# A change to a kernel

A Trainium2 kernel in raw Bass. Each change is traced through the code before it is run; then its result is given, and at the end why.

## The inputs

The reference program's inputs, by name, type and shape:

~~~text
L0_attn_hidden: float32 [16, 256, 128]
L0_attn_W_ctrl: float32 [128, 864]
L0_attn_b_ctrl: float32 [864]
L0_attn_W_block: float32 [64, 2, 2]
L0_attn_qconv_w: float32 [128, 4]
L0_attn_kconv_w: float32 [128, 4]
L0_attn_vconv_w: float32 [128, 4]
L0_attn_rms_m_w: float32 [8]
L0_attn_rms_v_w: float32 [128]
L0_attn_W_out: float32 [256, 128]
L0_attn_b_out: float32 [128]
L0_ffn_w_gate: float32 [352, 128]
L0_ffn_w_up: float32 [352, 128]
L0_ffn_w_down: float32 [128, 352]
~~~

## The kernel

This version passes the check below. Parts that the changes do not touch are left out, as marked.

~~~python
import concourse.bass as bass
from concourse import mybir
from contextlib import ExitStack
NB, NT, D = 16, 256, 128
NH, HD = 16, 8
F = 352
TAPS = 4
CT = 32
NC = NT // CT
NM = CT // 2
NTOK = NB * CT
NG = NTOK // 128
QB = 16
HH = 8
LO = D // HH
NZ = 6
# ... lines 17 to 19 left out
def build(nc, hidden, wcols, bcols, conv_rows, conv_cols, wblk, wffn_gate, wffn_up, wffn_down,
          wout, rmsm_col, rmsv_col, b_og, b_out, out, zscr, abscr, rscr):
# ... lines 22 to 24 left out
    with ExitStack() as ctx:
# ... lines 26 to 57 left out
        PQ = sb("PQ", [128, 2, NM, 128])
# ... lines 59 to 83 left out
        XNT = [sb(f"XNT{p}", [128, NB, CT]) for p in range(2)]
        Z = sb("Z", [128, NZ, NTOK])
# ... lines 86 to 90 left out
        LB = [sb(f"LB{p}", [128, LO, NZ, CT]) for p in range(2)]
        ABL = [sb(f"ABL{p}", [128, 4, CT]) for p in range(2)]
        SQ = sb("SQ", [128, LO, 2 * CT])
        ss, sr = sb("ss", [128, 2, 2 * CT]), sb("sr", [128, 2, 2 * CT])
        QK = [sb(f"QK{p}", [128, LO, 2, CT]) for p in range(2)]
        PR = sb("PR", [128, 2, LO, NM])
        CQ = sb("CQ", [128, 2, 2, NM])
        BC = [sb(f"BC{p}", [128, 2, 2, NM]) for p in range(2)]
        GA = [sb(f"GA{p}", [128, 2, NM]) for p in range(2)]
        A1B0 = sb("A1B0", [128, 2, NM])
        T1, T2 = sb("T1", [128, LO, NM]), sb("T2", [128, LO, NM])
        KH = [sb(f"KH{p}", [128, NM, 2, LO]) for p in range(2)]
        S = sb("S", [128, 2 * NM + 1, 2, HD, HD])
        MP = sb("MP", [128, 2, LO, HD])
        PD = sb("PD", [128, 2, 2, HD])
        DT = [sb(f"DT{p}", [128, NM, 2, LO]) for p in range(2)]
        OP = sb("OP", [128, 2, 128])
        OS = sb("OS", [128, 128])
        VP = sb("VP", [128, LO, 3])
        R = sb("R", [128, 2, NM, LO])
        TD = sb("TD", [128, NM, LO])
        RS = SQ[:, :, :].rearrange("q l t -> q (l t)")[:, 0:2 * NM * LO]
        rm, rq = sb("rm", [128, 64]), sb("rq", [128, 64])
        RO = [sb(f"RO{p}", [128, LO, CT]) for p in range(2)]
        VH = [sb(f"VH{p}", [128, HH, 3, CT]) for p in range(2)]
        PJ = [bank("PJ0"), bank("PJ1")]
        XT_B, GATE_B, UP_B, HT_B, M_B, V_B = (bank(n) for n in ("XT_B", "GATE_B", "UP_B", "HT_B", "M_B", "V_B"))
        R_B = XT_B
        VV = HT_B[:, 400:400 + NG]
        w_in, wf_in, cst, cv, cvd, cact, cact_d, wt_tr, wt_ev = (sem(n) for n in (
            "weights_loaded", "ffn_weights_loaded", "consts_set", "weights_ready", "weights_scaled", "weights_rounded", "setup_steps",
            "wt_transposed", "wt_copied"))
        x_in, xr_in, z_st, ro_st, oc_in, out_st = (sem(n) for n in (
            "x_loaded", "residual_loaded", "z_stored", "reads_stored", "outs_loaded", "out_stored"))
        lb_in = two("relaid_loaded")
        names = ("ln_stats ln_aggr ln_std ln_rstd xn_ready pj_done pj_evac f_evac n_ready f_ready sc_ready "
                 "rc_done sq_ready ss_ready st_ready ri_ready prepb cq_ready prod pred delta outer osum state gs "
                 "vprod vec reads rd_red rsq rms_sum rms_sd rms_inv vsq fin_m fin_v vsd vinv v2 sm outsum out_ready "
                 "qxd qxp xq_tr xqt gu sg hmul qhd qhp ht_tr ht dn gl gg og gt").split()
        s = {n: sem(n) for n in names}
        block = ctx.enter_context(nc.Block())
        def num(ch):
            return 2 * ch[0] + ch[1]
        def move(ch, d):
            return ch[0] + (ch[1] + d) // 2, (ch[1] + d) % 2
        def past(value):
            return not isinstance(value, int) or value > 0
# ... lines 138 to 144 stand in the diff
            for c in (0, 1):
                body((0, c), c)
            with eng.Fori(1, NC // 2 - 1) as i:
                body((i, 0), None)
                body((i, 1), None)
            for c in (NC - 2, NC - 1):
                body((c // 2, c % 2), c)
            after()
        def has(c, d):
            return c is None or 0 <= c + d < NC
        def bcast(ap, axis, n):
            shape = list(ap.shape)
            shape.insert(axis, n)
            return ap.unsqueeze(axis).broadcast_to(shape)
        hid_g = hidden.rearrange("(g l) t d -> l t g d", l=4)
        out_g = out.rearrange("(g l) t d -> l t g d", l=4)
        @block.sync
        def _(sp):
            def load_residual(ch):
                steps = steps_of(sp, ch)
                (n_out_ready,) = counts(sp, num(ch) + 1)
# ... lines 166 to 186 stand in the diff
                if past(n_vec):
# ... lines 188 to 195 stand in the diff
                (k, p), c = ch, num(ch)
                n_reads, n_vec, n_oc_in = counts(sp, 6 * c + 6, CT * c + CT, 32 * c)
                sp.wait_ge(s["reads"], n_reads)
                sp.wait_ge(s["vec"], n_vec)
                if past(n_oc_in):
                    sp.wait_ge(oc_in, n_oc_in)
                sp.dma_start(rscr[p, 0].rearrange("q l t -> q (l t)"), RO[p][:, :, :].rearrange("q l t -> q (l t)"))\
                    .then_inc(ro_st, 16)
                sp.dma_start(rscr[p, 1].rearrange("q (g e) t -> q g e t", e=2), VH[p][:, :, 0:2, :]).then_inc(ro_st, 16)
                n_ro_st, n_fin_v, n_vsq = counts(sp, 32 * c + 32, c, c)
                sp.wait_ge(ro_st, n_ro_st)
                if past(n_fin_v):
                    sp.wait_ge(s["fin_v"], n_fin_v)
                if past(n_vsq):
                    sp.wait_ge(s["vsq"], n_vsq)
                for n in range(2):
                    sp.dma_start(OC[:, n, :].rearrange("c (b t) -> c b t", t=CT),
                                 rscr[p, n].rearrange("(b h) l t -> (h l) b t", h=HH)).then_inc(oc_in, 16)
            def before():
                for dst, src in ((w_all[:, :], wcols), (b_all[:, :], bcols),
                                 (setup[:, 0:QKV * TAPS * 128], conv_rows.partition_broadcast(128)),
                                 (conv_col[:, :, :].rearrange("q n j -> q (n j)"), conv_cols),
                                 (blk[:, :, :].rearrange("q f e -> q (f e)"), wblk),
                                 (w_o[:, :, :], wout.rearrange("(n q) d -> q n d", q=128)),
                                 (rms_cols[:, 0:1], rmsm_col), (rms_cols[:, 1:2], rmsv_col),
                                 (bog_row[:, :], b_og), (bout_row[:, :], b_out)):
                    sp.dma_start(dst, src).then_inc(w_in, 16)
                sp.wait_ge(cst, 1)
                for n, w in enumerate((wffn_gate, wffn_up)):
                    for t in range(3):
                        r = min(128, F - 128 * t)
# ... lines 227 to 241 stand in the diff
                    store_z(move(ch, 2))
            def after():
                last = (NC // 2 - 1, 1)
                load_residual((NC // 2 - 1, 0))
                relay_reads(last)
                load_residual(last)
            run_chunks(sp, before, body, after)
        @block.gpsimd
        def _(pool):
            g = nc.gpsimd
            def quant_scaled(src, xh, rs, blocks, semaphore, value):
                return g.tensor_tensor(xh.rearrange("q (n b) -> q n b", b=QB), src.rearrange("q (n b) -> q n b", b=QB),
                                       bcast(rs, 2, QB), MUL).then_inc(semaphore, 1)
            def quant_round(xh, xm, sc, dsem, dval, psem, base, n):
                pool.wait_ge(dsem, dval)
                g.tensor_tensor(xh, xh, xm, ADD).then_inc(psem, 1)
                pool.wait_ge(psem, base + 2)
                g.tensor_tensor(xh, xh, xm, SUB).then_inc(psem, 1)
                pool.wait_ge(psem, base + 3)
            def x_scaled(ch):
                c, p = num(ch), ch[1]
                pool.wait_ge(s["qxd"], 6 * c + 4)
                if past(c):
                    pool.wait_ge(s["xq_tr"], c)
                quant_scaled(XN[p][:, :, :].rearrange("q g d -> q (g d)"), XH[:, :], xq_s[:, 3, :], 32, s["qxp"], 0)
            def x_round(ch):
                c = num(ch)
# ... lines 269 to 271 left out
            def h_scaled(ch):
                c = num(ch)
                pool.wait_ge(s["qhd"], 6 * c + 4)
                if past(NG * c):
                    pool.wait_ge(s["ht_tr"], NG * c)
                quant_scaled(HID[:, :], HH_[:, :], h_s[:, 3, :], 88, s["qhp"], 0)
# ... lines 278 to 292 left out
            def prepb_norm(ch):
# ... lines 294 to 296 left out
                if past(NM * (c - 1)):
                    pool.wait_ge(s["state"], NM * (c - 1))
                if past(6 * (c - 2) + 4):
                    pool.wait_ge(s["reads"], 6 * (c - 2) + 4)
                lb = LB[p][:, :, 0:2, :].rearrange("q (h i) n t -> q h i (n t)", i=HD)
# ... lines 302 to 309 left out
            def prepb_pair(ch):
# ... lines 311 to 322 left out
                v0, v1 = even(LB[p], 0, 2), odd(LB[p], 0, 2)
# ... lines 324 to 336 left out
            def state_slot(p, m):
                return 2 * NM if (p == 0 and m == 0) else NM * p + m
# ... lines 339 to 344 left out
            def reads_odd(ch):
                c, p = num(ch), ch[1]
                pool.wait_ge(s["state"], NM * c + NM)
                if past(2 * c):
                    pool.wait_ge(s["rd_red"], 2 * c)
                reads_times(ch, 1, 0, NM, NM * p + 1)
            def reads_even(ch):
                c, p = num(ch), ch[1]
                reads_times(ch, 0, 0, 1, state_slot(p, 0))
                reads_times(ch, 0, 1, NM, NM * p + 1)
                g.tensor_tensor(TD[:, :, :].rearrange("q m (h j) -> q m h j", j=HD),
                                DT[p][:, :, 0, :].rearrange("q m (h j) -> q m h j", j=HD),
                                bcast(BC[p][:, 1].rearrange("q h m -> q m h"), 3, HD), MUL).then_inc(s["reads"], 1)
            def reads_norm(ch):
                (k, p), c = ch, num(ch)
                pool.wait_ge(s["rms_inv"], c + 1)
                if past(32 * c):
                    pool.wait_ge(ro_st, 32 * c)
                for x in range(2):
                    g.tensor_tensor(RO[p][:, :, x:CT:2].rearrange("q (h j) m -> q m h j", j=HD),
                                    R[:, x].rearrange("q m (h j) -> q m h j", j=HD),
                                    bcast(rq[:, x * 32:x * 32 + 32].rearrange("q (m h) -> q m h", h=2), 3, HD),
                                    MUL).then_inc(s["reads"], 1)
            def angle_rest(ch):
                c = num(ch)
                pool.wait_ge(s["n_ready"], c + 1)
                if past(c):
                    pool.wait_ge(s["sc_ready"], c)
                g.tensor_tensor(YA[:, :], YA[:, :], YN[:, :], SUB).then_inc(s["f_ready"], 1)
# ... lines 374 to 381 stand in the diff
                pool.wait_ge(s["gl"], c + 1)
                pool.wait_ge(s["gt"], c + 1)
                if past(c):
                    pool.wait_ge(s["outsum"], c)
                g.tensor_tensor(GG[:, :], GL[:, :], GT[p][:, :], MUL).then_inc(s["gg"], 1)
            def finish(ch):
                (k, p), c = ch, num(ch)
                pool.wait_ge(s["sm"], c + 2)
                pool.wait_ge(s["gg"], c + 1)
                pool.wait_ge(xr_in, 64 * c + 64)
                g.tensor_tensor(SM[:, :], SM[:, :], GG[:, :], MUL).then_inc(s["outsum"], 1)
                pool.wait_ge(s["outsum"], c + 1)
                g.tensor_tensor(SM[:, :], SM[:, :], XR[:, :, :].rearrange("q g d -> q (g d)"), ADD)\
                    .then_inc(s["out_ready"], 1)
            def before():
                g.memset(wq_src[:, 0:768], 0.0).then_inc(cst, 1)
                g.memset(ident[:, :], 0.0).then_inc(cst, 1)
                g.memset(ones_row[:, :], 1.0).then_inc(cst, 1)
                g.memset(ones_col[:, :], 1.0).then_inc(cst, 1)
                g.memset(eps[:, 0:1], 1e-5).then_inc(cst, 1)
                g.memset(eps[:, 1:2], 1e-12).then_inc(cst, 1)
                g.memset(eps[:, 2:3], 1e-6).then_inc(cst, 1)
                g.memset(S[:, 2 * NM:2 * NM + 1], 0.0).then_inc(cst, 1)
                for p in range(2):
                    g.memset(VH[p][:, :, 2:3, :], 1.0).then_inc(cst, 1)
                g.memset(VH[1][:, :, 0:2, CT - 1:CT], 0.0).then_inc(cst, 1)
                for buffer, free in ((SM, out_st), (V2, s["sm"]), (XR[:, :, :].rearrange("q g d -> q (g d)"), s["out_ready"])):
# ... lines 409 to 414 left out
                                bcast(wq_s[:, 3, :], 2, QB), MUL).then_inc(cact, 1)
                pool.wait_ge(cvd, 6)
                g.tensor_tensor(wq_h[:, :], wq_h[:, :], wq_m[:, :], ADD).then_inc(cact, 1)
                pool.wait_ge(cact, 2)
                g.tensor_tensor(wq_h[:, :], wq_h[:, :], wq_m[:, :], SUB).then_inc(cact, 1)
                pool.wait_ge(cact, 3)
                g.tensor_tensor(wq_src[:, :].rearrange("q (n b) -> q n b", b=QB), wq_h[:, :].rearrange("q (n b) -> q n b", b=QB),
                                bcast(wq_s[:, 1, :], 2, QB), MUL).then_inc(cact, 1)
                angle_rest((0, 0))
                ret_cand((0, 0))
                prepb_norm((0, 0))
                prepb_pair((0, 0))
            def body(ch, c):
                nxt, nxt2, prv, prv2 = move(ch, 1), move(ch, 2), move(ch, -1), move(ch, -2)
                if c == 0:
                    angle_rest(nxt)
                x_scaled(ch)
                if has(c, -1):
                    reads_odd(prv)
                x_round(ch)
                if c == 0:
                    ret_cand(nxt)
                if has(c, -2):
                    finish(prv2)
                if has(c, -1):
                    reads_even(prv)
                if has(c, 2):
# ... lines 442 to 450 stand in the diff
                if has(c, 2):
                    ret_cand(nxt2)
                h_round(ch)
            def after():
                last = (NC // 2 - 1, 1)
                reads_odd(last)
                reads_even(last)
                finish((NC // 2 - 1, 0))
                reads_norm(last)
                gates(last)
                finish(last)
            run_chunks(pool, before, body, after)
        @block.scalar
        def _(act):
            a = nc.scalar
            def load_x(ch):
                steps = steps_of(act, ch)
                (n_xn_ready,) = counts(act, NG * num(ch))
                if past(n_xn_ready):
                    act.wait_ge(s["xn_ready"], n_xn_ready)
                for l in range(4):
                    act.dma_start(X[l * CT:(l + 1) * CT, :, :], hid_g[l, steps, :, :]).then_inc(x_in, 16)
            def ln_sqrt(ch):
                c, p = num(ch), ch[1]
                act.wait_ge(s["ln_aggr"], NG * c + NG)
                a.activation(ln_sd[p][:, :, 0], ln_mv[p][:, :, 1], ACT.Sqrt, bias=eps[:, 0:1]).then_inc(s["ln_std"], 1)
            def ln_normal(ch):
                (k, p), c = ch, num(ch)
                act.wait_ge(s["ln_rstd"], 2 * c + 2)
                if past(4 * (c - 2) + 1):
                    act.wait_ge(s["qxp"], 4 * (c - 2) + 1)
                if past(10 * (c - 2) + 1):
                    act.wait_ge(s["pj_done"], 10 * (c - 2) + 1)
                for t in range(NG):
                    a.activation(XN[p][:, t, :], X[:, t, :], ACT.Identity, bias=ln_sd[p][:, t, 2:3],
                                 scale=ln_sd[p][:, t, 1:2]).then_inc(s["xn_ready"], 1)
            def copy_xnt(ch):
                (k, p), c = ch, num(ch)
                if past(c - 1):
                    act.wait_ge(s["og"], c - 1)
                act.wait_ge(s["pj_done"], 10 * c + 1)
                a.activation(XNT[p][:, :, :], PJ[0][:, :].rearrange("q (b t) -> q b t", t=CT), ACT.Copy)\
                    .then_inc(s["pj_evac"], 1)
            def evac_qkv(ch, n, first=False):
# ... lines 495 to 501 stand in the diff
                if first:
                    t0 = TAPS - 1
                    for t in range(t0):
                        a.activation(dst[:, :, t], src[:, :, t], ACT.Silu, bias=conv_bias[:, n, TAPS - 1 - t:TAPS - t])
                a.activation(dst[:, :, t0:], src[:, :, t0:], ACT.Silu, bias=conv_bias[:, n, 0:1]).then_inc(s["pj_evac"], 1)
            def evac_cand(ch):
                c = num(ch)
                act.wait_ge(s["pj_done"], 10 * c + 3)
                if past(c):
                    act.wait_ge(s["rc_done"], c)
                a.activation(CAND[:, :], PJ[0][:, :], ACT.Silu, bias=b_all[:, 2:3]).then_inc(s["pj_evac"], 1)
            def evac_ang(ch):
                c = num(ch)
                act.wait_ge(s["pj_done"], 10 * c + 2)
                if past(c):
                    act.wait_ge(s["f_ready"], c)
                a.activation(YA[:, :], PJ[1][:, :], ACT.Identity, bias=ang_bias[:, :], scale=1.0 / TWO_PI)\
                    .then_inc(s["pj_evac"], 1)
            def sine(ch):
                c = num(ch)
                act.wait_ge(s["f_ready"], c + 1)
                if past(10 * c):
                    act.wait_ge(s["pj_done"], 10 * c)
                a.activation(YA[:, :], YA[:, :], ACT.Sin, scale=6.283185).then_inc(s["sc_ready"], 1)
            def evac_gates(ch):
                (k, p), c = ch, num(ch)
                act.wait_ge(s["pj_done"], 10 * c + 7)
                if past(2 * c):
                    act.wait_ge(s["f_evac"], 2 * c)
                if past(c):
                    act.wait_ge(s["rc_done"], c)
                a.activation(UPD[:, :], PJ[0][:, :], ACT.Sigmoid, bias=b_all[:, 0:1])
# ... lines 534 to 540 stand in the diff
                act.wait_ge(s["og"], c + 1)
                if past(c - 1):
                    act.wait_ge(s["gg"], c - 1)
# ... lines 544 to 550 stand in the diff
                    act.wait_ge(s["rms_sum"], c - 2)
                a.activation(SQ[:, :, :], LB[p][:, :, 0:2, :].rearrange("q l n t -> q l (n t)"), ACT.Square)\
                    .then_inc(s["sq_ready"], 1)
            def norms_sqrt(ch):
                c = num(ch)
                act.wait_ge(s["ss_ready"], c + 1)
                if past(14 * (c - 1) + 1):
                    act.wait_ge(s["prepb"], 14 * (c - 1) + 1)
                a.activation(sr[:, :, :], ss[:, :, :], ACT.Sqrt, bias=eps[:, 1:2]).then_inc(s["st_ready"], 1)
            def copy_xqt(ch):
                c = num(ch)
                act.wait_ge(s["xq_tr"], c + 1)
                if past(NG * c):
                    act.wait_ge(s["gu"], NG * c)
                a.activation(XQT[:, :], XT_B[:, :], ACT.Copy).then_inc(s["xqt"], 1)
            def silu_gate(ch, t):
                c = num(ch)
                act.wait_ge(s["gu"], NG * c + t + 1)
                if past(NG * c + t - 1):
                    act.wait_ge(s["hmul"], NG * c + t - 1)
                a.activation(SG[t % 2][:, :], GATE_B[:, 0:F], ACT.Silu).then_inc(s["sg"], 1)
            def copy_ht(ch, t):
                c = num(ch)
                act.wait_ge(s["ht_tr"], NG * c + t + 1)
                if past(NG * c + t - 1):
                    act.wait_ge(s["dn"], NG * c + t - 1)
                a.activation(HQT[t % 2][:, 0:2, :], HT_B[:, 0:256].rearrange("q (n d) -> q n d", d=128), ACT.Copy)
# ... lines 578 to 584 left out
            def reads_square(ch):
# ... lines 586 to 589 left out
                act.wait_ge(s["ss_ready"], min(c + 3, NC) if isinstance(c, int) else c + 3)
# ... lines 591 to 601 left out
            def vec_square(ch):
                (k, p), c = ch, num(ch)
                act.wait_ge(oc_in, 32 * c + 32)
                act.wait_ge(s["sm"], c + 1)
                a.activation(VSQ[:, :], OC[:, 1, :], ACT.Square, scale=D ** -0.5).then_inc(s["vsq"], 1)
            def vec_sqrt(ch):
                c = num(ch)
                act.wait_ge(s["fin_v"], c + 1)
                a.activation(v_s[:, 0, :], VV, ACT.Sqrt, bias=eps[:, 2:3]).then_inc(s["vsd"], 1)
            def vec_scale(ch):
                c = num(ch)
                act.wait_ge(s["vinv"], c + 1)
                act.wait_ge(s["sm"], c + 1)
                for t in range(NG):
                    ins = a.activation(V2[:, t * 128:(t + 1) * 128], V_B[:, t * 128:(t + 1) * 128], ACT.Copy,
                                       scale=v_s[:, 1, t:t + 1])
                ins.then_inc(s["v2"], 1)
            def store_out(ch):
                steps = steps_of(act, ch)
                (n_out_ready,) = counts(act, num(ch) + 2)
                act.wait_ge(s["out_ready"], n_out_ready)
                o = SM[:, :].rearrange("q (g d) -> q g d", g=NG)
                for l in range(4):
                    act.dma_start(out_g[l, steps, :, :], o[l * CT:(l + 1) * CT, :, :]).then_inc(out_st, 16)
            def before():
                load_x((0, 0))
                act.wait_ge(cst, 12)
                ln_sqrt((0, 0))
                ln_normal((0, 0))
# ... lines 631 to 636 stand in the diff
                evac_cand((0, 0))
                evac_qkv((0, 0), 0, first=True)
                evac_qkv((0, 0), 1, first=True)
                sine((0, 0))
                evac_qkv((0, 0), 2, first=True)
                evac_gates((0, 0))
                out_gate((0, 0))
                copy_xnt((0, 1))
                evac_ang((0, 1))
                evac_cand((0, 1))
                evac_qkv((0, 1), 0)
                squares((0, 0))
                norms_sqrt((0, 0))
                evac_qkv((0, 1), 1)
                evac_qkv((0, 1), 2)
                for n in range(2):
                    act.wait_ge(wt_tr, n + 1)
                    a.activation(w_gu[:, n, :], (GATE_B, UP_B)[n][:, 0:F], ACT.Copy).then_inc(wt_ev, 1)
                act.wait_ge(wt_tr, 3)
                a.activation(w_dn[:, 0:2, :], XT_B[:, 0:256].rearrange("q (n d) -> q n d", d=128), ACT.Copy)
                a.activation(w_dn[0:F - 256, 2, :], XT_B[0:F - 256, 256:384], ACT.Copy).then_inc(wt_ev, 1)
            def body(ch, c):
                nxt, nxt2, prv, prv2 = move(ch, 1), move(ch, 2), move(ch, -1), move(ch, -2)
# ... lines 660 to 667 stand in the diff
                    ln_sqrt(nxt2)
                    ln_normal(nxt2)
# ... lines 670 to 691 stand in the diff
                if has(c, -1):
                    copy_ht(prv, 1)
                if has(c, 2):
                    evac_qkv(nxt2, 2)
                silu_gate(ch, 3)
                if has(c, -1):
                    copy_ht(prv, 2)
                    copy_ht(prv, 3)
                    silu_down(prv)
                    reads_square(prv)
                if has(c, -2):
                    store_out(prv2)
                if has(c, 2):
                    sine(nxt2)
                if has(c, -1):
                    reads_sqrt(prv)
                if has(c, 2):
                    evac_gates(nxt2)
                if has(c, 1):
                    out_gate(nxt)
            def after():
                last, last2 = (NC // 2 - 1, 1), (NC // 2 - 1, 0)
                vec_square(last2)
                vec_sqrt(last2)
                vec_scale(last2)
                reads_square(last)
                reads_sqrt(last)
# ... lines 719 to 729 left out
        def _(dve):
# ... lines 731 to 781 left out
            def h_mul(ch, t):
                c = num(ch)
                dve.wait_ge(s["sg"], NG * c + t + 1)
                if past(4 * (c - 1) + 1):
                    dve.wait_ge(s["qhp"], 4 * (c - 1) + 1)
                v.tensor_tensor(HID[:, t * F:(t + 1) * F], SG[t % 2][:, :], UP_B[:, 0:F], MUL).then_inc(s["hmul"], 1)
            def sumsq(ch):
                c = num(ch)
                dve.wait_ge(s["sq_ready"], c + 1)
                if past(c):
                    dve.wait_ge(s["st_ready"], c)
                v.tensor_reduce(ss[:, :, :], SQ[:, :, :].rearrange("q (h i) t -> q h t i", i=HD), AX.X, ADD)\
                    .then_inc(s["ss_ready"], 1)
            def inv_norms(ch):
                c = num(ch)
                dve.wait_ge(s["st_ready"], c + 1)
                v.reciprocal(sr[:, :, :], sr[:, :, :]).then_inc(s["ri_ready"], 1)
            def pair_dots(ch):
                c = num(ch)
                dve.wait_ge(s["prepb"], 14 * c + 3)
                if past(14 * (c - 1) + 6):
                    dve.wait_ge(s["prepb"], 14 * (c - 1) + 6)
                v.tensor_reduce(CQ[:, :, :, :].rearrange("q x h m -> q (x h) m"),
                                PR[:, :, :, :].rearrange("q x (h i) m -> q (x h) m i", i=HD), AX.X, ADD)\
                    .then_inc(s["cq_ready"], 1)
            def angle_round(ch):
                c = num(ch)
                dve.wait_ge(s["pj_evac"], 8 * c + 2)
                if past(c):
                    dve.wait_ge(s["f_ready"], c)
                v.tensor_scalar(YN[:, :], YA[:, :], ROUND_INT, ROUND_INT, ADD, SUB).then_inc(s["n_ready"], 1)
            def rotations(ch):
# ... lines 814 to 820 stand in the diff
            def reads_meansq(ch):
                c = num(ch)
                dve.wait_ge(s["rsq"], c + 1)
                if past(c):
                    dve.wait_ge(s["rms_sd"], c)
                v.tensor_reduce(rm[:, :], RS[:, :].rearrange("q (n j) -> q n j", j=HD), AX.X, ADD)\
                    .then_inc(s["rms_sum"], 1)
            def reads_inv(ch):
                c = num(ch)
                dve.wait_ge(s["rms_sd"], c + 1)
                v.reciprocal(rq[:, :], rq[:, :]).then_inc(s["rms_inv"], 1)
            def vec_inv(ch):
                c = num(ch)
                dve.wait_ge(s["vsd"], c + 1)
                v.reciprocal(v_s[:, 1, :], v_s[:, 0, :]).then_inc(s["vinv"], 1)
            def final_sum(ch):
                c = num(ch)
                dve.wait_ge(s["v2"], c + 1)
                dve.wait_ge(s["fin_m"], c + 1)
                dve.wait_ge(out_st, 64 * c + 64)
                v.tensor_tensor(SM[:, :], M_B[:, :], V2[:, :], ADD).then_inc(s["sm"], 1)
            def vec_step(ch, t, part):
                (k, p), c = ch, num(ch)
                n = CT * c + t
                if part == 0:
                    if past(n):
                        dve.wait_ge(s["vec"], n)
                    prev = VH[1 - p][:, :, :, CT - 1] if t == 0 else VH[p][:, :, :, t - 1]
                    v.tensor_tensor(VP[:, :, :].rearrange("q (g e) f -> q g e f", e=2),
                                    LB[p][:, :, 3:6, t].rearrange("q (g e) f -> q g e f", e=2),
# ... lines 851 to 855 left out
            def pair_step(ch, m, fill):
                (k, p), c = ch, num(ch)
                n = NM * c + m
                qk, lb = QK[p], LB[p]
                slot = 2 * NM if (p == 0 and m == 0) else NM * p + m
# ... lines 861 to 886 left out
                if m == NM - 1:
                    if past(7 * (c - 1) + 3):
                        dve.wait_ge(s["reads"], 6 * (c - 1) + 3)
                for hl in range(2):
                    ins = v.scalar_tensor_tensor(S[:, NM * p + m + 1, hl].rearrange("q i j -> q (i j)"),
# ... lines 892 to 923 left out
                ln_aggregate((0, 1))
                ln_inverse((0, 1))
                dve.wait_ge(wf_in, 112)
                quant_scale(wq_src[:, :], wq_s, cvd, 0)
                dve.wait_ge(cact, 1)
                quant_magic(wq_h[:, :], wq_m[:, :], cvd, 0)
                angle_round((0, 0))
                rotations((0, 0))
                sumsq((0, 0))
                inv_norms((0, 0))
                pair_dots((0, 0))
            def body(ch, c):
                (k, p) = ch
                nxt, nxt2, prv, prv2 = move(ch, 1), move(ch, 2), move(ch, -1), move(ch, -2)
                def fill(m):
                    if c == 0:
                        if m == 0:
                            angle_round(nxt)
                        if m == 3:
                            rotations(nxt)
                    if m == 0 and has(c, 2):
                        ln_stats(nxt2)
                        dve.wait_ge(s["ln_stats"], NG * num(nxt2) + NG)
                    if m == 0:
                        x_scale(ch)
                    if has(c, 2):
                        if m == 0:
# ... lines 951 to 977 stand in the diff
                            reads_meansq(prv)
                        if m == 13:
                            reads_inv(prv)
                    if m == 12:
                        h_magic(ch)
                dve.wait_ge(s["prepb"], 14 * num(ch) + 14)
                if past(32 * (num(ch) - 1)):
                    dve.wait_ge(ro_st, 32 * (num(ch) - 1))
                for m in range(NM):
                    pair_step(ch, m, fill)
            def after():
                last, last2 = (NC // 2 - 1, 1), (NC // 2 - 1, 0)
                vec_inv(last2)
                final_sum(last2)
                reads_meansq(last)
                reads_inv(last)
                vec_inv(last)
                final_sum(last)
            run_chunks(dve, before, body, after)
        @block.tensor
        def _(pe):
            mm, tr = nc.tensor.matmul, nc.tensor.transpose
            def turn(c, u):
                if u < 2:
                    if past(2 * c - 1 + u):
                        pe.wait_ge(s["f_evac"], 2 * c - 1 + u)
                else:
                    if past(8 * c + u - 1):
                        pe.wait_ge(s["pj_evac"], 8 * c + u - 1)
# ... lines 1007 to 1014 left out
            def project(ch, u, col, first=False):
                c, p = num(ch), ch[1]
                turn(c, u)
                if u == 1:
                    pe.wait_ge(s["pj_evac"], 8 * c + 1)
# ... lines 1020 to 1047 left out
            def reads_sum(ch, x):
                c = num(ch)
                if isinstance(c, int):
# ... lines 1051 to 1104 left out
            def final(ch):
                (k, p), c = ch, num(ch)
                pe.wait_ge(oc_in, 32 * c + 32)
                pe.wait_ge(s["gt"], min(c + 3, NC) if isinstance(c, int) else c + 3)
# ... lines 1109 to 1143 left out
            def body(ch, c):
                nxt, nxt2, prv, prv2 = move(ch, 1), move(ch, 2), move(ch, -1), move(ch, -2)
                if c == 0:
                    project(nxt, 6, W_UG)
                    project(nxt, 7, W_AB)
                    rotate(nxt)
# ... lines 1150 to 1152 left out
                if has(c, 2):
                    transpose_xn(nxt2)
                transpose_xq(ch)
                if has(c, 2):
                    project(nxt2, *TURNS[0])
                    project(nxt2, *TURNS[1])
                gate_up(ch, 0)
                for t in range(1, NG):
                    if has(c, 2):
                        project(nxt2, *TURNS[1 + t])
# ... lines 1163 to 1170 left out
                if has(c, 2):
                    project(nxt2, *TURNS[5])
                    project(nxt2, *TURNS[6])
                    rotate(nxt2)
                if has(c, 1):
                    out_gate(nxt)
# ... lines 1177 to 1185 left out
def kernel(**inputs):
# ... lines 1187 to 1191 left out
    W, b = np.asarray(inputs[pre + "W_ctrl"]), np.asarray(inputs[pre + "b_ctrl"])
    off = np.cumsum([0, D, D // 2, D, D, D, D, NH, NH, D])
    ug, ang, cand, q, k, v, al, be, og = (slice(off[i], off[i + 1]) for i in range(9))
    ab = np.array([(off[6] + 2 * hh + hl, off[7] + 2 * hh + hl)[n] for hh in range(HH) for n in range(2) for hl in range(2)])
    cols = [W[:, ug], W[:, ang], W[:, ang], W[:, cand], W[:, q], W[:, k], W[:, v], W[:, ab], W[:, og]]
    bab = np.concatenate([b[ab], np.zeros(96, b.dtype)])
    bcol = np.stack([b[ug], np.concatenate([b[ang], b[ang]]), b[cand], b[q], b[k], b[v], bab], axis=1)
    conv = np.stack([np.asarray(inputs[pre + n]) for n in ("qconv_w", "kconv_w", "vconv_w")])
    wb = np.asarray(inputs[pre + "W_block"])
    arrays = {
        "hidden": x,
        "wcols": np.ascontiguousarray(np.concatenate(cols, axis=1)),
        "bcols": np.ascontiguousarray(bcol),
        "conv_rows": np.ascontiguousarray(conv.transpose(0, 2, 1).reshape(-1)),
        "conv_cols": np.ascontiguousarray(conv.transpose(1, 0, 2).reshape(D, -1)),
        "wblk": np.ascontiguousarray(np.concatenate([wb, wb[:, :, ::-1]]).reshape(128, 4)),
        "w_gate": np.ascontiguousarray(inputs["L0_ffn_w_gate"]),
        "w_up": np.ascontiguousarray(inputs["L0_ffn_w_up"]),
        "w_down": np.ascontiguousarray(inputs["L0_ffn_w_down"]),
        "w_out": np.ascontiguousarray(inputs[pre + "W_out"]),
        "rms_m": np.ascontiguousarray(np.tile(np.asarray(inputs[pre + "rms_m_w"]), NH).reshape(D, 1)),
        "rms_v": np.ascontiguousarray(np.asarray(inputs[pre + "rms_v_w"]).reshape(D, 1)),
        "b_og": np.ascontiguousarray(b[og].reshape(1, D)),
        "b_out": np.ascontiguousarray(np.asarray(inputs[pre + "b_out"]).reshape(1, D)),
    }
    nc = bacc.Bacc("TRN2", target_bir_lowering=False, num_devices=1)
# ... lines 1218 to 1224 stand in the diff
    r = run(nc, [{n + "_in": a for n, a in arrays.items()}], core_ids=[0])
    return r.results[0]["out_dram"]
~~~

## The check

Each version is built for the chip and then run in the instruction-level simulator with its race detector on. The run must end, and the outputs must be finite and agree with the reference within bounds. A version can fail by a data race, a semaphore race, a deadlock, NaN or inf, wrong values, a read of memory that it has not written, or a refusal by the build. The simulator fills memory that was never written with NaN and refuses most reads of bytes that still belong to an earlier tile.

## Change 1, to the kernel above

~~~diff
--- before.py
+++ after.py
@@ -138,7 +138,7 @@
         def counts(eng, *values):
             return [x if isinstance(x, int) else eng.snap(eng.to_reg(x)) for x in values]
         def steps_of(eng, ch):
-            start = num(ch) * CT
+            start = num(ch) * CT if isinstance(ch[0], int) else (num(ch) * CT) % NT
             return bass.ds(start if isinstance(start, int) else eng.snap(eng.to_reg(start), min_val=0, max_val=NT - CT), CT)
         def run_chunks(eng, before, body, after):
             before()
@@ -166,21 +166,29 @@
                 sp.wait_ge(s["out_ready"], n_out_ready)
                 for l in range(4):
                     sp.dma_start(XR[l * CT:(l + 1) * CT, :, :], hid_g[l, steps, :, :]).then_inc(xr_in, 16)
+            def store_qkv(ch):
+                (k, p), c = ch, num(ch)
+                n_pj_evac, n_lb_in = counts(sp, 8 * c + 6, 48 * k)
+                sp.wait_ge(s["pj_evac"], n_pj_evac)
+                if past(n_lb_in):
+                    sp.wait_ge(lb_in[p], n_lb_in)
+                sp.dma_start(zscr[p, 0].rearrange("b c n t -> c n b t"),
+                             Z[:, 0:3, :].rearrange("c n (b t) -> c n b t", t=CT)).then_inc(z_st, 16)
             def store_z(ch):
                 (k, p), c = ch, num(ch)
-                n_pj_evac, n_f_evac, n_rc_done, n_lb_in = counts(sp, 8 * c + 8, 2 * c + 2, c + 1, 32 * k)
+                n_pj_evac, n_f_evac, n_rc_done, n_lb_in = counts(sp, 8 * c + 8, 2 * c + 2, c + 1, 48 * k)
                 sp.wait_ge(s["pj_evac"], n_pj_evac)
                 sp.wait_ge(s["f_evac"], n_f_evac)
                 sp.wait_ge(s["rc_done"], n_rc_done)
                 if past(n_lb_in):
                     sp.wait_ge(lb_in[p], n_lb_in)
-                sp.dma_start(zscr[p].rearrange("b c n t -> c n b t"),
-                             Z[:, :, :].rearrange("c n (b t) -> c n b t", t=CT)).then_inc(z_st, 16)
+                sp.dma_start(zscr[p, 1].rearrange("b c n t -> c n b t"),
+                             Z[:, 3:, :].rearrange("c n (b t) -> c n b t", t=CT)).then_inc(z_st, 16)
                 sp.dma_start(abscr[p].rearrange("b c t -> c b t"), AB[:, :].rearrange("c (b t) -> c b t", t=CT))\
                     .then_inc(z_st, 16)
             def load_relaid(ch):
                 (k, p), c = ch, num(ch)
-                n_z_st, n_state, n_vec, n_prepb = counts(sp, 32 * c + 32, NM * (c - 1), CT * (c - 1), 14 * (c - 1))
+                n_z_st, n_state, n_vec, n_prepb = counts(sp, 48 * c + 48, NM * (c - 1), CT * (c - 1), 14 * (c - 1))
                 sp.wait_ge(z_st, n_z_st)
                 if past(n_state):
                     sp.wait_ge(s["state"], n_state)
@@ -188,8 +196,9 @@
                     sp.wait_ge(s["vec"], n_vec)
                 if past(n_prepb):
                     sp.wait_ge(s["prepb"], n_prepb)
-                sp.dma_start(LB[p][:, :, :, :].rearrange("q l n t -> q (l n t)"),
-                             zscr[p].rearrange("b (h l) n t -> (b h) (l n t)", l=LO)).then_inc(lb_in[p], 16)
+                for n in range(2):
+                    sp.dma_start(LB[p][:, :, 3 * n:3 * n + 3, :].rearrange("q l n t -> q l (n t)"),
+                                 zscr[p, n].rearrange("b (h l) n t -> (b h) l (n t)", l=LO)).then_inc(lb_in[p], 16)
                 sp.dma_start(ABL[p][:, :, :].rearrange("q a t -> q (a t)"),
                              abscr[p].rearrange("b (h a) t -> (b h) (a t)", a=4)).then_inc(lb_in[p], 16)
             def relay_reads(ch):
@@ -227,15 +236,19 @@
                         sp.dma_start(wq_src[0:r, (3 * n + t) * 128:(3 * n + t + 1) * 128], w[128 * t:128 * t + r, :])\
                             .then_inc(wf_in, 16)
                 sp.dma_start(wq_src[:, 768:NWQ], wffn_down).then_inc(wf_in, 16)
+                store_qkv((0, 0))
                 store_z((0, 0))
                 load_relaid((0, 0))
             def body(ch, c):
                 if c == 0:
+                    store_qkv((0, 1))
                     store_z((0, 1))
                 if has(c, 1):
                     load_relaid(move(ch, 1))
                 if has(c, -2):
                     load_residual(move(ch, -2))
+                if has(c, 2):
+                    store_qkv(move(ch, 2))
                 if has(c, -1):
                     relay_reads(move(ch, -1))
                 if has(c, 2):
@@ -374,8 +387,8 @@
             def ret_cand(ch):
                 (k, p), c = ch, num(ch)
                 pool.wait_ge(s["pj_evac"], 8 * c + 7)
-                if past(32 * c):
-                    pool.wait_ge(z_st, 32 * c)
+                if past(48 * c):
+                    pool.wait_ge(z_st, 48 * c)
                 g.tensor_tensor(Z[:, 5, :], RET[:, :], CAND[:, :], MUL).then_inc(s["rc_done"], 1)
             def gates(ch):
                 (k, p), c = ch, num(ch)
@@ -442,9 +455,9 @@
                     angle_rest(nxt2)
                 if has(c, 1):
                     prepb_norm(nxt)
-                h_scaled(ch)
                 if has(c, 1):
                     prepb_pair(nxt)
+                h_scaled(ch)
                 if has(c, -1):
                     gates(prv)
                     reads_norm(prv)
@@ -495,7 +508,7 @@
                 (k, p), c = ch, num(ch)
                 act.wait_ge(s["pj_done"], 10 * c + 4 + n)
                 if past(32 * c):
-                    act.wait_ge(z_st, 32 * c)
+                    act.wait_ge(z_st, 48 * c)
                 src = PJ[(1 + n) % 2][:, :].rearrange("q (b t) -> q b t", t=CT)
                 dst = Z[:, n, :].rearrange("q (b t) -> q b t", t=CT)
                 t0 = 0
@@ -534,7 +547,7 @@
                 a.activation(RET[:, :], PJ[0][:, :], ACT.Sigmoid, bias=neg_bug[:, :], scale=-1.0).then_inc(s["pj_evac"], 1)
                 act.wait_ge(s["pj_done"], 10 * c + 8)
                 if past(32 * c):
-                    act.wait_ge(z_st, 32 * c)
+                    act.wait_ge(z_st, 48 * c)
                 a.activation(AB[:, :], PJ[1][0:32, :], ACT.Sigmoid, bias=b_all[0:32, 6:7]).then_inc(s["pj_evac"], 1)
             def out_gate(ch):
                 (k, p), c = ch, num(ch)
@@ -544,7 +557,7 @@
                 a.activation(GT[p][:, :], M_B[:, :], ACT.Sigmoid).then_inc(s["gt"], 1)
             def squares(ch):
                 (k, p), c = ch, num(ch)
-                act.wait_ge(lb_in[p], 32 * k + 32)
+                act.wait_ge(lb_in[p], 48 * k + 48)
                 if past(c):
                     act.wait_ge(s["ss_ready"], c)
                 if past(c - 2):
@@ -631,6 +644,7 @@
                 load_x((0, 1))
                 ln_sqrt((0, 1))
                 ln_normal((0, 1))
+                load_x((1, 0))
                 act.wait_ge(cv, 1)
                 copy_xnt((0, 0))
                 evac_ang((0, 0))
@@ -660,8 +674,6 @@
                 if c == 0:
                     sine(nxt)
                     evac_gates(nxt)
-                if has(c, 2):
-                    load_x(nxt2)
                 if has(c, -2):
                     vec_square(prv2)
                 if has(c, 2):
@@ -670,22 +682,24 @@
                 if has(c, -2):
                     vec_sqrt(prv2)
                     vec_scale(prv2)
+                if has(c, 1):
+                    squares(nxt)
                 if has(c, 2):
                     copy_xnt(nxt2)
                 copy_xqt(ch)
                 if has(c, 2):
                     evac_ang(nxt2)
                     evac_cand(nxt2)
+                if has(c, 3):
+                    load_x(move(ch, 3))
+                if has(c, 1):
+                    norms_sqrt(nxt)
                 silu_gate(ch, 0)
-                if has(c, 1):
-                    squares(nxt)
                 if has(c, 2):
                     evac_qkv(nxt2, 0)
                 silu_gate(ch, 1)
                 if has(c, -1):
                     copy_ht(prv, 0)
-                if has(c, 1):
-                    norms_sqrt(nxt)
                 if has(c, 2):
                     evac_qkv(nxt2, 1)
                 silu_gate(ch, 2)
@@ -814,7 +828,7 @@
                 (k, p), c = ch, num(ch)
                 dve.wait_ge(s["pj_evac"], 8 * c + 7)
                 if past(32 * c):
-                    dve.wait_ge(z_st, 32 * c)
+                    dve.wait_ge(z_st, 48 * c)
                 for f in range(2):
                     dve.wait_ge(s["pj_done"], 10 * c + 9 + f)
                     v.tensor_tensor(Z[:, 3 + f, :], PJ[f][:, :], UPD[:, :], MUL).then_inc(s["f_evac"], 1)
@@ -951,27 +965,27 @@
                             ln_aggregate(nxt2)
                         if m == 1:
                             ln_inverse(nxt2)
-                        if m == 5:
+                        if m == 4:
                             angle_round(nxt2)
                         if m == 14:
                             rotations(nxt2)
-                    if m == 2:
+                    if m == 1:
                         x_magic(ch)
                     if has(c, -2):
                         if m == 2:
                             vec_inv(prv2)
                         if m == 3:
                             final_sum(prv2)
-                    if 5 <= m < 5 + NG:
-                        h_mul(ch, m - 5)
+                    if 6 <= m < 6 + NG:
+                        h_mul(ch, m - 6)
                     if has(c, 1):
-                        if m == 6:
+                        if m == (6 if c == 0 else 3):
                             sumsq(nxt)
-                        if m == 8:
+                        if m == (8 if c == 0 else 5):
                             inv_norms(nxt)
-                    if m == 9:
+                    if m == 10:
                         h_scale(ch)
-                    if m == 10 and has(c, 1):
+                    if m == (10 if c == 0 else 8) and has(c, 1):
                         pair_dots(nxt)
                     if has(c, -1):
                         if m == 11:
@@ -1218,7 +1232,7 @@
     f = mybir.dt.float32
     args = [nc.dram_tensor(n + "_in", a.shape, f, kind="ExternalInput").ap() for n, a in arrays.items()]
     o = nc.dram_tensor("out_dram", (NB, NT, D), f, kind="ExternalOutput").ap()
-    zscr = nc.dram_tensor("z_scratch", (2, NB, D, NZ, CT), f).ap()
+    zscr = nc.dram_tensor("z_scratch", (2, 2, NB, D, NZ // 2, CT), f).ap()
     abscr = nc.dram_tensor("ab_scratch", (2, NB, 32, CT), f).ap()
     rscr = nc.dram_tensor("reads_scratch", (2, 2, 128, LO, CT), f).ap()
     build(nc, *args, o, zscr, abscr, rscr)
~~~

### Trace

**Step 1. The hunks in order.**
- `steps_of`: a start that depends on the loop register becomes `(num(ch) * CT) % NT`.
- `store_qkv` is new: it reads `Z[:, 0:3]`, writes `zscr[p, 0]`, and uses `pj_evac`, `lb_in[p]`, `z_st`.
- `store_z` stores `Z[:, 3:]` to `zscr[p, 1]` and waits `lb_in` at `48 * k`.
- `load_relaid` fills LB in two halves plus ABL, after `z_st` reaches `48c+48`.
- Sync `before`/`body`: a `store_qkv` call precedes each `store_z`, and in the body it precedes `relay_reads`.
- Pool: `ret_cand` waits `48 * c`; `h_scaled` moves behind `prepb_pair`.
- ACT: `z_st` waits at 48c; `squares` waits `48k+48`; `load_x` runs one chunk earlier; `squares(nxt)` moves up; `norms_sqrt(nxt)` moves in front of `silu_gate(ch, 0)`.
- DVE: `rotations` waits 48c; fill positions change for `angle_round`, `x_magic`, `h_mul`, `sumsq`, `inv_norms`, `h_scale`, `pair_dots`.
- `zscr` becomes `(2, 2, NB, D, 3, CT)`.

**Step 2. Counts on `z_st` and `lb_in`.** Each chunk makes three stores: 16 from `store_qkv` and 32 from `store_z`, so 48. Chunk 0 ends at 48, chunk 1 at 96, chunk 7 at 384. `load_relaid(c)` waits 48, 96, ..., 384. Can `store_qkv(c)` help an early pass of a wait at 48c on DVE or Pool? It is issued only after `pj_evac` reaches 8c+6, and ACT's `evac_qkv(c)` had already waited `z_st` 48c, so all earlier stores had landed. The Trainium skill's DMA page warns that an intermediate value says nothing about which bytes landed; here only full totals are waited for. `lb_in[p]` receives three increments of 16 per load, so 48k and 48k+48 match.

**Step 3. Bytes of the split scratch.** In `zscr[p, n]` each channel holds 3*32 = 96 floats. The view `b (h l) n t -> (b h) l (n t)` has h stride 768 and b stride 12288 = 16*768, so b and h merge. The LB side, `[:, :, 3n:3n+3, :]`, has runs of 96 in rows of 192, with the partition in dim 0. Channels 0..2 and 3..5 are both written before `squares` reads 0:2 and `vec_step` reads 3:6. `store_qkv` reads Z channels 0..2 after evacuation number 8c+6, which is `evac_qkv(ch, 2)`. The overwrite of `zscr[p, 0]` follows the load two chunks back through `lb_in[p]`.

**Step 4. `load_x` one chunk earlier.** `before` loads chunks 0, 1, 2, and body c loads c+3. Body 0 loads 3; body 2 loads 5; body 5, still in the Fori with `c` None, loads chunk 8. Its start is 8*32 % 256 = 0, within bounds. It waits `xn_ready` at 4*8 = 32, which `ln_normal(7)` reaches in body 5. X is overwritten with data that no printed line consumes. For chunk c+3 the wait is 4(c+3), already met by `ln_normal(nxt2)` in the same body, so no X bytes are lost. The Trainium skill does not say whether `%` lowers in a register expression; the bounds given to `snap` hold for its values.

**Step 5. Sync order.** Does `store_qkv(c+2)` in front of `relay_reads(c-1)` block ACT? ACT body c uses `oc_in` only for chunk c-2, which is 32(c-1), from sync body c-1. DVE waits `ro_st` 32(c-1), from `relay_reads(c-2)`, also body c-1. No cycle arises there.

**Step 6. `squares(nxt)` in body 0.** It needs `lb_in[1]` at 48, hence `store_z((0,1))`, hence `f_evac` 4, from `rotations(nxt)` at DVE m = 3. DVE fills 0 to 2 need from ACT only `ln_sqrt(nxt2)`, which precedes `squares`. The Pool work on this path, `angle_rest(nxt)` and `x_scaled`, precedes anything that waits on ACT's later instructions. `squares(1)` therefore proceeds after m = 3. SQ shares bytes with RS; in body 0 no reads chunk exists yet, and later `squares(c+1)` waits `rms_sum` c-1, met at m = 11 of body c-1.

**Step 7. `norms_sqrt(nxt)` in body 0.** The new ACT order is `squares(nxt)`, `copy_xnt(nxt2)`, `copy_xqt(ch)`, `evac_ang`, `evac_cand`, `load_x`, `norms_sqrt(nxt)`, `silu_gate(ch, 0)`. `norms_sqrt` for chunk 1 executes `act.wait_ge(s["ss_ready"], c + 1)`, value 2. `ss_ready` is incremented only by `sumsq`: `sumsq((0, 0))` in DVE's `before` gives 1, and `sumsq(nxt)` must give 2.

Where does DVE reach `sumsq(nxt)` in body 0? `if m == (6 if c == 0 else 3)` gives m = 6. Within the same `fill(6)`, the earlier statement is `if 6 <= m < 6 + NG: h_mul(ch, m - 6)`, so `h_mul(ch, 0)` is issued first. It does `dve.wait_ge(s["sg"], NG * c + t + 1)`, which is `sg` >= 1. `sg` is incremented by `silu_gate`, whose first call is `silu_gate(ch, 0)` of body 0, after `norms_sqrt(nxt)` on ACT.

The ring is: ACT holds at `ss_ready` >= 2 in front of `silu_gate(0, 0)`; DVE holds at `sg` >= 1 in front of `sumsq(1)`. The Trainium skill's PSUM page gives ScalarE and VectorE as strict FIFO queues, so neither can pass its wait.

**Step 8. Could an earlier value break the ring?** `before` on ACT has no `silu_gate`, so `sg` is 0. `before` on DVE has one `sumsq`, so `ss_ready` is 1. In the old code `h_mul(ch, 0)` ran at m = 5, and ACT issued `silu_gate` 0 and 1 before `norms_sqrt`, so its release did not depend on `sumsq(nxt)`. For c >= 1 the new `sumsq` sits at m = 3, ahead of `h_mul` at 6, and those trips have no ring; only c == 0 keeps 6. Body 0 is always executed.

**Step 9. Remaining places.** Pool `prepb_pair(nxt)` now precedes `h_scaled(ch)`. It depends on `pair_dots` at m = 8 (10 for c = 0), while `h_scale` is at m = 10. For c = 0, m = 10, `h_scale` comes first in `fill` and `pair_dots` second; the internal waits of `h_scale` are left out. `x_magic` at m = 1 needs `x_scaled(ch)`, which depends on `x_scale` at m = 0. `angle_round(nxt2)` at m = 4 needs `evac_ang(nxt2)`, ahead of `norms_sqrt` on ACT.

**Step 10. Weighing.** The store split, its counts and the prefetch hold on the printed lines. The ring of step 7 is met on every schedule in the first body, before any output is stored. A build refusal over `%` is the only earlier possibility, and a small one. The forecast is that the run stops with ACT waiting on `ss_ready` and DVE waiting on `sg`.

Verdict before the run: it deadlocks (chance of passing: 3 in 100).

### Result

The version deadlocked.

~~~text
DeadlockException: Deadlock detected!
simulate(): machine quiescent with 42 timeline(s) still parked — deadlock:
  core 0 I-1119: parked on SemWait { wait: SyncWait { sync_type: semaphore, id: 130, ant_name: Some("ss_ready"), wait_mode: sem_ge_imm, wait_value: Some(2), wait_reg: None }, receive_overhead_ns: 4 }
  core 0 I-2187: parked on SemWait { wait: SyncWait { sync_type: semaphore, id: 164, ant_name: Some("sg"), wait_mode: sem_ge_imm, wait_value: Some(1), wait_reg: None }, receive_overhead_ns: 7 }
  core 0 I-4964: parked on SemWait { wait: SyncWait { sync_type: semaphore, id: 164, ant_name: Some("sg"), wait_mode: sem_ge_imm, wait_value: Some(1), wait_reg: None }, receive_overhead_ns: 29 }
[cut]
~~~

## Trying a fix

Step 7 found it: `ss_ready` at 2 is `norms_sqrt` for chunk 1 on ACT; `sg` at 1 is `h_mul(ch, 0)` on DVE, and likely also a left-out PE wait. `sumsq(nxt)` must precede `h_mul` but follow `rotations(nxt)` at `m == 3`; slot 5 does both.

~~~diff
--- before.py
+++ after.py
@@ -980,5 +980,5 @@
                         h_mul(ch, m - 6)
                     if has(c, 1):
-                        if m == (6 if c == 0 else 3):
+                        if m == (5 if c == 0 else 3):
                             sumsq(nxt)
                         if m == (8 if c == 0 else 5):
~~~

At m = 5 `sumsq(nxt)` waits only for `squares(nxt)`, which `rotations(nxt)` at m = 3 lets through the stores and the reload. `ss_ready` then reaches 2, `norms_sqrt` passes and `silu_gate` feeds `h_mul` at m = 6. Counts and space stay the same. The risk is a second fault beyond body 0: left-out waits around `prepb_pair` and `h_scaled`, or the wrapped load of chunk 8. The traced counts outweigh it. Chance of passing: 84 in 100.

The patched version passed the check.

The run confirms that slot 5 frees body 0 and that later bodies and the wrapped load pass; the patched version was not run on a chip. The patch cures the fault and gives up only the slot-6 placement in body 0. "waits only for `squares(nxt)`" is false: `sumsq(nxt)` also waits `st_ready` 1, met by `norms_sqrt((0, 0))` in `before`. The PE wait was a guess at left-out lines.

## Why change 1 failed

The deciding rule is that an in-order engine must not hold a wait in front of the work that the other engine needs before it can satisfy that wait. It rests on the code's waits and on the Trainium skill's PSUM page. By that rule a chip would hang too (not run).

Before the change, two `silu_gate` calls ahead of `norms_sqrt(nxt)` protected the order of `h_mul` before `sumsq`.

The trace in hindsight. The forecast of the deadlock was right. Step 7 decided it, and step 8 rightly confined the ring to body 0.

Step 3 is false in "h stride 768" and "16*768": `LO` is 16, so h strides 16*96 = 1536 and b strides 12288 = 8*1536. The merge still holds.

Step 6 is false in "need from ACT only `ln_sqrt(nxt2)`": `angle_round(nxt)` at m = 0 also waits `pj_evac` 8*1+2 = 10. `evac_ang((0, 1))` in `before` supplies it, so the conclusion stands. Its list of the Pool work on this path is also short: `store_z((0, 1))` waits `rc_done` 2, so `x_round(ch)` and `ret_cand(nxt)` lie on the path too. `ret_cand(nxt)` waits `pj_evac` 15, which `evac_gates(nxt)` gives ahead of `squares(nxt)` on ACT, so this does not change the conclusion either.

Step 9 guessed at the left-out body of `prepb_pair` and left the waits of `h_scale` open. The patched version keeps both orders, as well as the `%` in `steps_of`, so those doubts are settled for the build and the simulator.

To carry over. When a wait is moved ahead of other work on one in-order engine, find the instruction that satisfies it on the other engine, and check that neither it nor anything queued before it waits, directly or through a third engine, on work now behind the moved wait. Do this separately for any trip, such as `c == 0`, that has its own placement.
